# A change to a kernel

A Trainium2 kernel in Tile. Each change is traced through the code before it is run; then its result is given, and at the end why.

## The inputs

From the reference program:

~~~python
kernel_name = 'mk_conv_attn_hybrid_d2_conv_nhwc96_b0d37e'
~~~

The reference program's inputs, by name, type and shape:

~~~text
x: float32 [4, 64, 64, 96]
L0_conv_ln_gamma: float32 [96]
L0_conv_ln_beta: float32 [96]
L0_conv_W_in: float32 [96, 4896]
L0_conv_b_in: float32 [4896]
L0_conv_W_out: float32 [96, 96]
L0_conv_b_out: float32 [96]
L1_attn_Wqkv: float32 [96, 288]
L1_attn_bqkv: float32 [288]
L1_attn_Wff: float32 [96, 96]
L1_attn_bff: float32 [96]
L1_ffn_W1: float32 [384, 96]
L1_ffn_b1: float32 [384]
L1_ffn_W2: float32 [96, 384]
L1_ffn_b2: float32 [96]
~~~

## The kernel

This version passes the check below.

~~~python
from contextlib import ExitStack
import concourse.bass as bass
import concourse.tile as tile
from concourse import mybir
from concourse.masks import make_identity
from concourse._compat import with_exitstack
F32 = mybir.dt.float32
F32R = mybir.dt.float32r
F16 = mybir.dt.float16
F8 = mybir.dt.float8e5
AF = mybir.ActivationFunctionType
ALU = mybir.AluOpType
AX = mybir.AxisListType
P = 128
B, H, W, C = 4, 64, 64, 96
L = H * W
S = 16
CA = C + 1
J = 4
TC = P * J
NCH = L // TC
N = B * NCH
NCG = C // 32
NSH = S // 4
NT = NCG * NSH
G = 32
GR = C // G
HEADS = 6
D = C // HEADS
HID = 4 * C
NK = HID // P
A0, B0, C0 = 3 * C, 3 * C + C * S, 3 * C + 2 * C * S
FRONT = -22
SUMS = -15
FFN0 = 28
ON_POOL = (1, 3, 6, 10)
XBUFS = 14
DRAIN_EVERY = 2
@with_exitstack
def conv_attn_hybrid_kernel(
    ctx: ExitStack,
    tc: tile.TileContext,
    x: bass.AP,
    ln_gamma: bass.AP,
    ln_beta: bass.AP,
    w_in: bass.AP,
    b_in: bass.AP,
    w_out: bass.AP,
    b_out: bass.AP,
    wqkv: bass.AP,
    bqkv: bass.AP,
    wff: bass.AP,
    bff: bass.AP,
    w1: bass.AP,
    b1: bass.AP,
    w2: bass.AP,
    b2: bass.AP,
    out: bass.AP,
):
    nc = tc.nc
    PSUM = bass.MemoryType.PSUM
    ctx.enter_context(tc.manual_schedule())
    const = ctx.enter_context(tc.tile_pool(name="const", bufs=1))
    big = ctx.enter_context(tc.tile_pool(name="big", bufs=2))
    work = ctx.enter_context(tc.tile_pool(name="work", bufs=2))
    small = ctx.enter_context(tc.tile_pool(name="small", bufs=4))
    psum = ctx.enter_context(tc.tile_pool(name="psum", bufs=1, space=PSUM))
    dram = ctx.enter_context(tc.tile_pool(name="dram", bufs=1, space=bass.MemoryType.DRAM))
    BANKS = {"A": 2, "B": 1, "C": 1, "M": 3, "G": 1}
    BUFS = {
        "x": XBUFS, "gx": 2, "z": 2, "xat": 2,
        "xf": 1, "lo": 1, "xs": 2, "xl": 2, "d": 1, "du": 1, "d4": 6, "du4": 6, "gate": 2,
        "bu": 5, "h": 3, "cha": 2, "chb": 3,
        "xn2": 1, "xq": 1, "h16": 1, "hr": 1, "hq": 1, "y16": 1, "yb": 1, "o": 1,
    }
    def bank(tag, shape, name):
        return psum.tile(shape, F32, tag=tag, name=name, bufs=BANKS[tag])
    def sb(tag, shape, dtype, name):
        pool = big if tag in ("x", "gx", "z") else work
        return pool.tile(shape, dtype, tag=tag, name=name, bufs=BUFS[tag])
    x_v = x.rearrange("b h w c -> b (h w c)").rearrange(
        "b (i j p c) -> b i p j c", i=NCH, p=P, j=J
    )
    gx_v = x.rearrange("b h w c -> b (h w c)").rearrange(
        "b (i p j c) -> b i p j c", i=NCH, p=P, j=J
    )
    out_v = out.rearrange("b h w c -> b (h w c)").rearrange(
        "b (i j p c) -> b i p j c", i=NCH, p=P, j=J
    )
    xt, gxt = {}, {}
    def load_x(b, i):
        t = xt[b, i] = sb("x", [P, J, C], F32, f"x_{b}_{i}")
        nc.sync.dma_start(t, x_v[b, i])
    def load_gx(b, i, tag="gx"):
        t = gxt[b, i] = sb(tag, [P, J, C], F32, f"gx_{b}_{i}")
        nc.sync.dma_start(t, gx_v[b, i])
    for i in range(NCH):
        load_gx(0, i, "x")
    def load_raw(tag, c0, n):
        t = sb(tag, [P, n], F32, f"raw{c0}")
        nc.sync.dma_start(t[0:C, :], w_in[:, c0 : c0 + n])
        nc.sync.dma_start(t[C:P, :], w_in[64:C, c0 : c0 + n])
        return t
    raw0 = load_raw("cha", 0, A0)
    raws = [load_raw("chb", c0, C * S) for c0 in (B0, A0)]
    load_x(0, 0)
    raws.append(load_raw("chb", C0, C * S))
    load_x(0, 1)
    gam = const.tile([C, 1], F32, name="gam")
    nc.scalar.dma_start(gam, ln_gamma.unsqueeze(1))
    bet = const.tile([C, 1], F32, name="bet")
    nc.scalar.dma_start(bet, ln_beta.unsqueeze(1))
    b_dug = const.tile([C, 3], F32, name="b_dug")
    for k in range(3):
        nc.scalar.dma_start(b_dug[:, k : k + 1], b_in[k * C : (k + 1) * C].unsqueeze(1))
    brow = sb("bu", [3 * NCG, 32 * S], F32, "brow")
    for k, c0 in enumerate((B0, A0, C0)):
        nc.scalar.dma_start(
            brow[k * NCG : (k + 1) * NCG, :],
            b_in[c0 : c0 + C * S].rearrange("(g n) -> g n", g=NCG),
        )
    w_o = const.tile([CA, C], F32, name="w_o")
    nc.scalar.dma_start(w_o[0:C, :], w_out)
    nc.scalar.dma_start(w_o[C:CA, :], b_out.unsqueeze(0))
    w_qkv = const.tile([CA, 3 * C], F32, name="w_qkv")
    nc.scalar.dma_start(w_qkv[0:C, :], wqkv)
    nc.scalar.dma_start(w_qkv[C:CA, :], bqkv.unsqueeze(0))
    w_ff = const.tile([C, C], F32, name="w_ff")
    nc.scalar.dma_start(w_ff, wff)
    w_qt = const.tile([CA, CA], F32, name="w_qt")
    kvff = const.tile([CA, C], F32, name="kvff")
    nc.scalar.dma_start(kvff[C:CA, :], bff.unsqueeze(0))
    w1_q = const.tile([C, HID], F8, name="w1_q")
    w2_q = const.tile([P, NK, C], F8, name="w2_q")
    b1_q = const.tile([P, NK], F32, name="b1_q")
    b2_q = const.tile([P, C], F32, name="b2_q")
    w1_sb = sb("hq", [P, NK, C], F32, "w1_sb")
    nc.scalar.dma_start(w1_sb, w1.rearrange("(m p) k -> p m k", p=P))
    w2_sb = sb("xn2", [C, HID], F32, "w2_sb")
    nc.scalar.dma_start(w2_sb, w2)
    b1_sb = sb("hr", [NK, P], F32, "b1_sb")
    nc.scalar.dma_start(b1_sb, b1.rearrange("(m p) -> m p", p=P))
    b2_sb = sb("y16", [P, C], F32, "b2_sb")
    nc.scalar.dma_start(b2_sb, b2.partition_broadcast(P))
    ident = const.tile([P, P], F32, name="ident")
    make_identity(nc, ident)
    ones = const.tile([P, P], F32, name="ones")
    nc.gpsimd.memset(ones, 1.0)
    def blocks(name, heads, width, value):
        t = const.tile([C, heads, width], F32, name=name)
        nc.gpsimd.memset(t, value)
        nc.gpsimd.affine_select(
            out=t, in_=t, compare_op=ALU.is_ge, fill=0.0, base=0,
            pattern=[[-width, heads], [0, width]], channel_multiplier=1,
        )
        nc.gpsimd.affine_select(
            out=t, in_=t, compare_op=ALU.is_ge, fill=0.0, base=width - 1,
            pattern=[[width, heads], [0, width]], channel_multiplier=-1,
        )
        return t.rearrange("p h d -> p (h d)")
    third = blocks("third", G, GR, 1.0 / GR)
    mhalf = const.tile([P, J], F32, name="mhalf")
    nc.gpsimd.memset(mhalf, -0.5)
    fold = const.tile([P, 32], F32, name="fold")
    nc.gpsimd.tensor_tensor(fold, ident[:, 0:32], ident[:, 32:64], ALU.add)
    nc.gpsimd.tensor_tensor(fold, fold, ident[:, 64:96], ALU.add)
    nc.gpsimd.tensor_tensor(fold, fold, ident[:, 96:128], ALU.add)
    hmask = blocks("hmask", HEADS, D, D ** -0.5)
    yg = const.tile([CA, TC], F32, name="yg")
    nc.gpsimd.memset(yg[C:CA, :], 1.0)
    xa_t, xal_t = [], []
    for r in range(2):
        t = const.tile([P, J, CA], F32, tag=f"xa{r}", name=f"xa{r}")
        nc.gpsimd.memset(t[:, :, C:CA], 1.0)
        xa_t.append(t)
        t = const.tile([CA, J, P], F32, tag=f"xal{r}", name=f"xal{r}")
        nc.gpsimd.memset(t[C:CA], 1.0)
        xal_t.append(t)
    nc.gpsimd.memset(w_qt[C:CA, :], 0.0)
    nc.gpsimd.memset(w_qt[C:CA, C:CA], 1.0)
    gram_ps = bank("G", [CA, CA], "gram")
    nc.vector.memset(gram_ps, 0.0)
    def split_low(dst, src, engine):
        engine.tensor_tensor(dst[:, 1], src, dst[:, 0].bitcast(F32), ALU.subtract)
    def split_copies(dst):
        v = dst.bitcast(F32)
        nc.sync.dma_start(v[0:64, 2], v[0:64, 0])
        nc.sync.dma_start(v[64:P, 2], v[0:64, 1])
    def project(ps, wt, split):
        xs, xl = split
        for n, mv in enumerate((xs, xs, xl)):
            nc.tensor.matmul(ps, lhsT=wt[:, n], rhs=mv, start=(n == 0), stop=(n == 2))
    w_dug = const.tile([P, 3, 3 * C], F32R, name="w_dug")
    w_bac = [const.tile([P, 3, NCG, NSH * P], F32R, name=f"w_{k}") for k in range(3)]
    b_bac = const.tile([P, NSH, 3, NCG], F32, name="b_bac")
    def cols(k, cg):
        return (
            w_bac[k][:, :, cg].rearrange("k n (s c) -> k n s c", s=S),
            raws[k][:, cg * 32 * S : (cg + 1) * 32 * S].rearrange("k (c s) -> k s c", s=S),
        )
    def high_dug():
        nc.scalar.copy(w_dug[:, 0], raw0)
    def low_dug():
        split_low(w_dug, raw0, nc.gpsimd)
        split_copies(w_dug)
    def high(k):
        for cg in range(NCG):
            dst, src = cols(k, cg)
            nc.scalar.copy(dst[:, 0], src)
    def low(k, cg, engine):
        split_low(*cols(k, cg), engine)
        if cg == NCG - 1:
            split_copies(w_bac[k].rearrange("k n g c -> k n (g c)"))
    def biases():
        row = sb("bu", [3 * NCG, NSH * P], F32, "bias")
        nc.vector.tensor_copy(
            row.rearrange("g (s c) -> g s c", s=S), brow.rearrange("g (c s) -> g s c", s=S)
        )
        ps = bank("M", [P, NSH, 3 * NCG], "bias_ps")
        for sh in range(NSH):
            nc.tensor.transpose(
                ps[:, sh, :], row[:, sh * P : (sh + 1) * P], ident[: 3 * NCG, : 3 * NCG]
            )
        nc.vector.tensor_copy(b_bac.rearrange("p h k g -> p h (k g)"), ps)
    def weights_attention():
        ps = bank("M", [C, CA], "wq_ps")
        nc.tensor.transpose(ps, w_qkv[:, 0:C], ident[:CA, :CA])
        nc.vector.tensor_copy(w_qt[0:C, :], ps)
    def weights_ffn1():
        ps = bank("M", [C, HID], "w1_ps")
        for m in range(NK):
            nc.tensor.transpose(ps[:, m * P : (m + 1) * P], w1_sb[:, m, :], ident)
        nc.vector.tensor_copy(w1_q, ps, saturate=False)
    def weights_ffn2():
        ps = bank("M", [P, NK, C], "w2_ps")
        for m in range(NK):
            nc.tensor.transpose(ps[:, m, :], w2_sb[:, m * P : (m + 1) * P], ident[:C, :C])
        nc.vector.tensor_copy(w2_q, ps, saturate=False)
    def weights_bias():
        ps = bank("M", [P, NK], "b1_ps")
        nc.tensor.transpose(ps, b1_sb, ident[:NK, :NK])
        b1_8 = small.tile([P, NK], F8, tag="b1_8", name="b1_8", bufs=1)
        nc.vector.tensor_copy(b1_8, ps, saturate=False)
        nc.vector.tensor_copy(b1_q, b1_8)
        b2_8 = small.tile([P, C], F8, tag="b2_8", name="b2_8", bufs=1)
        nc.vector.tensor_copy(b2_8, b2_sb, saturate=False)
        nc.vector.tensor_copy(b2_q, b2_8)
    class LayerNorm:
        def __init__(self, eps, nm):
            self.eps, self.nm = eps, nm
        def stats(self, src):
            st = small.tile([P, J, 6], F32, tag="st", name=f"st_{self.nm}")
            self.mv = small.tile([P, J, 2], F32, tag="mv", name=f"mv_{self.nm}")
            for j in range(J):
                nc.vector.bn_stats(st[:, j, :], src[:, j, :])
            for j in range(J):
                nc.vector.bn_aggr(self.mv[:, j, :], st[:, j, :])
        def rstd(self):
            self.r = small.tile([P, J], F32, tag="rstd", name=f"rstd_{self.nm}")
            nc.gpsimd.tensor_scalar(self.r, self.mv[:, :, 1], self.eps, None, ALU.add)
            nc.gpsimd.tensor_tensor(self.r, self.r, mhalf, ALU.pow)
        def shift(self):
            self.nmr = small.tile([P, J], F32, tag="nmr", name=f"nmr_{self.nm}")
            nc.vector.scalar_tensor_tensor(
                self.nmr, self.mv[:, :, 0], -1.0, self.r, ALU.mult, ALU.mult
            )
        def apply(self, dst, src):
            for j in range(J):
                nc.scalar.activation(
                    dst[:, j, 0:C], src[:, j, :], AF.Identity,
                    bias=self.nmr[:, j : j + 1], scale=self.r[:, j : j + 1],
                )
        def apply_vector(self, dst, src):
            for j in range(J):
                nc.vector.tensor_scalar(
                    dst[:, j, 0:C], src[:, j, :], self.mv[:, j, 0:1], self.r[:, j : j + 1],
                    ALU.subtract, ALU.mult,
                )
    steps = {}
    def at(step, fn, *args):
        steps.setdefault(step, []).append((fn, args))
    gn = {}
    class GroupNorm:
        def __init__(self, b):
            self.b = b
            self.mv = small.tile([C, 2], F32, tag="gmv", name=f"gmv_{b}", bufs=2)
        def transpose(self, n, tag, name):
            self.ps = bank(tag, [C, TC], f"{name}_ps_{self.b}_{n}")
            for j in range(J):
                nc.tensor.transpose(
                    self.ps[:, j * P : (j + 1) * P], gxt[self.b, n][:, j, :], ident
                )
        def stats(self, n):
            if n == 0:
                self.st = small.tile([C, NCH, 6], F32, tag="gst", name="gst_0", bufs=1)
            nc.vector.bn_stats(self.st[:, n, :], self.ps)
        def aggregate(self):
            nc.vector.bn_aggr(self.mv, self.st)
        def first(self):
            self.transpose(0, "M", "gc")
            t = small.tile([C, 1], F32, tag="gc", name=f"gc_{self.b}", bufs=2)
            nc.scalar.activation(self.ps, self.ps, AF.Copy, accum_out=t)
            self.c = small.tile([C, 1], F32, tag="gmc", name=f"gmc_{self.b}", bufs=2)
            nc.scalar.activation(self.c, t, AF.Copy, scale=-1.0 / TC)
            self.s = small.tile([C, 2, NCH], F32, tag="gsq", name=f"gsq_{self.b}", bufs=2)
        def sums(self, n):
            self.transpose(n, "M", "gx")
            for k, fn in enumerate((AF.Identity, AF.Square)):
                nc.scalar.activation(
                    self.ps, self.ps, fn, bias=self.c if k == 0 else 0.0,
                    accum_out=self.s[:, k, n : n + 1],
                )
        def moments(self):
            t = small.tile([C, 2], F32, tag="gt", name=f"gt_{self.b}", bufs=2)
            nc.vector.tensor_reduce(t, self.s, AX.X, ALU.add)
            nc.vector.tensor_scalar_mul(t, t, 1.0 / L)
            nc.vector.tensor_tensor(self.mv[:, 0:1], t[:, 0:1], self.c, ALU.subtract)
            nc.vector.tensor_tensor(t[:, 0:1], t[:, 0:1], t[:, 0:1], ALU.mult)
            nc.vector.tensor_tensor(self.mv[:, 1:2], t[:, 1:2], t[:, 0:1], ALU.subtract)
        def mean(self):
            ps = bank("M", [C, 2], f"gm_ps_{self.b}")
            nc.tensor.matmul(ps[:, 0:1], lhsT=third, rhs=self.mv[:, 0:1], start=True, stop=True)
            self.m = small.tile([C, 2], F32, tag="gm", name=f"gm_{self.b}", bufs=2)
            nc.vector.tensor_copy(self.m[:, 0:1], ps[:, 0:1])
            w = small.tile([C, 1], F32, tag="gw", name=f"gw_{self.b}", bufs=2)
            nc.vector.tensor_tensor(w, self.mv[:, 0:1], self.m[:, 0:1], ALU.subtract)
            nc.vector.scalar_tensor_tensor(
                w, w, w, self.mv[:, 1:2], ALU.mult, ALU.add
            )
            self.w = w
        def root(self):
            ps = bank("M", [C, 2], f"gv_ps_{self.b}")
            nc.tensor.matmul(ps[:, 0:1], lhsT=third, rhs=self.w, start=True, stop=True)
            v = small.tile([C, 1], F32, tag="gv", name=f"gv_{self.b}", bufs=2)
            nc.vector.tensor_scalar(v, ps[:, 0:1], 1e-5, None, ALU.add)
            nc.gpsimd.tensor_tensor(self.m[:, 1:2], v, mhalf[0:C, 0:1], ALU.pow)
        def diagonal(self):
            self.dg = sb("o", [C, 2, C], F32, f"gdg_{self.b}")
            for k in range(2):
                nc.scalar.activation(
                    self.dg[:, k, :], ident[0:C, 0:C], AF.Copy, scale=self.m[:, k : k + 1]
                )
        def spread(self):
            ps = bank("M", [P, 2, C], f"gmr_ps_{self.b}")
            nc.tensor.matmul(
                ps.rearrange("p k c -> p (k c)"), lhsT=ones[0:C, :],
                rhs=self.dg.rearrange("p k c -> p (k c)"), start=True, stop=True,
            )
            t = small.tile([P, 2, C], F32, tag="gmr", name=f"gmr_{self.b}", bufs=2)
            nc.scalar.copy(t, ps)
            gn[self.b] = [t[:, k, :].unsqueeze(1).to_broadcast([P, J, C]) for k in range(2)]
    def group_norm(b, s0):
        q = {}
        def make():
            q["g"] = GroupNorm(b)
            q["g"].first()
        def call(name, *args):
            getattr(q["g"], name)(*args)
        when = [s0 + SUMS + NT * n for n in range(NCH)]
        if b == 1:
            when[0:2] = 4, 7
        at(when[0] - 5, load_gx, b, 0)
        at(when[0] - 2, make)
        for n in range(NCH):
            if n:
                at(max(when[n] - 4, when[n - 1]), load_gx, b, n)
            at(when[n], call, "sums", n)
        for n, name in enumerate(("moments", "mean", "root", "diagonal", "spread")):
            at(when[-1] + 1 + n, call, name)
    split, rep, gate = {}, {}, {}
    class Front:
        def __init__(self, b, i):
            self.b, self.i, self.nm = b, i, f"{b}_{i}"
            self.ln = LayerNorm(1e-3, f"c_{self.nm}")
        def centre(self, engine):
            self.t = sb("z", [P, J, C], F32, f"z_{self.nm}")
            engine.tensor_tensor(self.t, xt[self.b, self.i], gn[self.b][0], ALU.subtract)
        def scale(self, engine):
            engine.tensor_tensor(self.t, self.t, gn[self.b][1], ALU.mult)
        def stats(self):
            self.ln.stats(self.t)
        def apply(self):
            self.ln.apply(self.t, self.t)
        def transpose(self):
            self.ps = bank("M", [C, TC], f"xnt_ps_{self.nm}")
            for j in range(J):
                nc.tensor.transpose(self.ps[:, j * P : (j + 1) * P], self.t[:, j, :], ident)
        def high(self):
            self.xf = sb("xf", [C, TC], F32, f"xf_{self.nm}")
            nc.scalar.activation(self.xf, self.ps, AF.Identity, scale=gam, bias=bet)
            self.xs = sb("xs", [P, TC], F32R, f"xs_{self.nm}")
            nc.scalar.copy(self.xs[0:C, :], self.xf)
        def low(self):
            lo = sb("lo", [C, TC], F32R, f"lo_{self.nm}")
            xs, xl = self.xs, sb("xl", [P, TC], F32R, f"xl_{self.nm}")
            nc.vector.tensor_tensor(lo, self.xf, xs[0:C, :].bitcast(F32), ALU.subtract)
            nc.sync.dma_start(xl[0:64, :].bitcast(F32), lo[0:64, :].bitcast(F32))
            nc.sync.dma_start(xl[64:P, :].bitcast(F32), lo[0:64, :].bitcast(F32))
            nc.sync.dma_start(xs[C:P, :].bitcast(F32), lo[64:C, :].bitcast(F32))
            split[self.b, self.i] = xs, xl
        def proj(self, k):
            self.ps = bank("M", [C, TC], f"dug{k}_ps_{self.nm}")
            project(self.ps, w_dug[:, :, k * C : (k + 1) * C], split[self.b, self.i])
        def d_out(self):
            self.d = sb("d", [C, TC], F32, f"d_{self.nm}")
            nc.scalar.activation(self.d, self.ps, AF.Identity, bias=b_dug[:, 2:3])
        def du_out(self):
            self.du = sb("du", [C, TC], F32, f"du_{self.nm}")
            nc.vector.scalar_tensor_tensor(
                self.du, self.ps, b_dug[:, 0:1], self.d, ALU.add, ALU.mult
            )
            for cg in range(NCG):
                for tag, src in (("d4", self.d), ("du4", self.du)):
                    t = sb(tag, [P, TC], F32, f"{tag}_{self.nm}_{cg}")
                    for q in range(4):
                        nc.sync.dma_start(
                            t[q * 32 : (q + 1) * 32, :], src[cg * 32 : (cg + 1) * 32, :]
                        )
                    rep[tag, self.b, self.i, cg] = t
        def gate_out(self):
            gate[self.b, self.i] = sb("gate", [C, TC], F32, f"gate_{self.nm}")
            nc.scalar.activation(
                gate[self.b, self.i], self.ps, AF.Sigmoid, bias=b_dug[:, 1:2]
            )
    def front(b, i, s0):
        f, s = Front(b, i), s0 + FRONT
        if (b, i) not in xt:
            at(s - 3, load_x, b, i)
        at(s, f.centre, nc.gpsimd)
        at(s + 1, f.scale, nc.gpsimd)
        at(s + 2, f.stats)
        at(s + 3, f.ln.rstd)
        at(s + 4, f.ln.shift)
        at(s + 5, f.apply)
        at(s + 8, f.transpose)
        at(s + 9, f.high)
        at(s + 10, f.low)
        at(s + 12, f.proj, 2)
        at(s + 13, f.d_out)
        at(s + 13, f.proj, 0)
        at(s + 14, f.du_out)
        at(s + 20, f.proj, 1)
        at(s + 21, f.gate_out)
    state = {}
    chs = {}
    class Tile:
        def __init__(self, k):
            self.g, self.r = divmod(k, NT)
            self.sh, self.cg = divmod(self.r, NCG)
            self.b, self.i = divmod(self.g, NCH)
            self.nm = f"{self.b}_{self.i}_{self.sh}_{self.cg}"
            self.cols = slice(self.sh * P, (self.sh + 1) * P)
            self.on_pool = self.r in ON_POOL
        def proj(self, tag, wt):
            ps = bank(tag, [P, TC], f"{tag}ps_{self.nm}")
            project(ps, wt[:, :, self.cg, self.cols], split[self.b, self.i])
            return ps
        def bias(self, k):
            return b_bac[:, self.sh, k, self.cg : self.cg + 1]
        def b_proj(self):
            self.b_ps = self.proj("B", w_bac[0])
        def b_copy(self):
            self.bu = sb("bu", [P, TC], F32, f"bu_{self.nm}")
            nc.scalar.activation(self.bu, self.b_ps, AF.Identity, bias=self.bias(0))
        def b_mul(self):
            nc.gpsimd.tensor_tensor(
                self.bu, self.bu, rep["du4", self.b, self.i, self.cg], ALU.mult
            )
        def a_proj(self):
            self.a_ps = self.proj("A", w_bac[1])
        def a_mul(self):
            nc.vector.scalar_tensor_tensor(
                self.a_ps, self.a_ps, self.bias(1), rep["d4", self.b, self.i, self.cg],
                ALU.add, ALU.mult,
            )
        def scan(self):
            self.h = sb("h", [P, TC], F32, f"h_{self.nm}")
            nc.vector.tensor_tensor_scan(
                self.h, self.a_ps, self.bu,
                0.0 if self.i == 0 else state[self.sh, self.cg], ALU.mult, ALU.add,
            )
        def keep(self):
            if self.i < NCH - 1:
                st = small.tile(
                    [P, 1], F32, tag=f"state{self.sh}{self.cg}", name=f"state_{self.nm}", bufs=2
                )
                nc.scalar.copy(st, self.h[:, TC - 1 : TC])
                state[self.sh, self.cg] = st
        def c_proj(self):
            self.c_ps = self.proj("C", w_bac[2])
        def slot(self):
            if self.cg == 0:
                chs[self.g, self.sh] = sb(
                    "chb" if self.sh else "cha", [P, NCG, TC], F32, f"ch_{self.nm}"
                )
            return chs[self.g, self.sh][:, self.cg, :]
        def c_mul(self):
            nc.vector.scalar_tensor_tensor(
                self.slot(), self.c_ps, self.bias(2), self.h, ALU.add, ALU.mult
            )
        def c_copy(self):
            self.ch = self.slot()
            nc.scalar.activation(self.ch, self.c_ps, AF.Identity, bias=self.bias(2))
        def c_mul_pool(self):
            nc.gpsimd.tensor_tensor(self.ch, self.ch, self.h, ALU.mult)
    y_ps = {}
    def gather(g, sh):
        nc.gpsimd.dma_start(chs[g, 0], chs.pop((g, sh)), accum_op=ALU.add)
    def state_sum(g):
        ps = y_ps[g] = bank("M", [C, TC], f"y_ps_{g}")
        todo = [sh for sh in range(NSH) if (g, sh) in chs]
        for sh in todo:
            t = chs.pop((g, sh))
            for cg in range(NCG):
                nc.tensor.matmul(
                    ps[cg * 32 : (cg + 1) * 32, :], lhsT=fold, rhs=t[:, cg, :],
                    start=(sh == todo[0]), stop=(sh == todo[-1]),
                    tile_position=(0, 32 * cg), skip_group_check=True,
                )
    xat = {}
    def tail(b, i, s0):
        nm, g = f"{b}_{i}", b * NCH + i
        v, ln = {}, LayerNorm(1e-5, f"a_{nm}")
        t, xa = xt[b, i], xa_t[i % 2]
        def gated():
            nc.vector.tensor_tensor(yg[0:C, :], y_ps.pop(g), gate.pop((b, i)), ALU.mult)
        def project_out():
            ps = v["ps"] = bank("M", [P, J, C], f"o_ps_{nm}")
            for j in range(J):
                nc.tensor.matmul(
                    ps[:, j, :], lhsT=yg[:, j * P : (j + 1) * P], rhs=w_o, start=True, stop=True
                )
        def residual():
            nc.vector.tensor_tensor(t, v["ps"], t, ALU.add)
        def transpose():
            ps = v["ps"] = bank("M", [C, J, P], f"xat_ps_{nm}")
            for j in range(J):
                nc.tensor.transpose(ps[:, j, :], xa[:, j, 0:C], ident)
        def keep():
            v["xat"] = sb("xat", [C, J, P], F32, f"xat_{nm}")
            nc.scalar.copy(v["xat"], v["ps"])
        def spill():
            d = xat[b, i] = dram.tile([C, J, P], F32, tag="xat", name=f"xatd_{nm}", bufs=NCH + 4)
            nc.sync.dma_start(d, v["xat"])
        def gram():
            for j in range(J):
                nc.tensor.matmul(
                    gram_ps, lhsT=xa[:, j, :], rhs=xa[:, j, :], start=False,
                    stop=(i == NCH - 1 and j == J - 1), skip_group_check=True,
                )
        at(s0 + 5, state_sum, g)
        at(s0 + 6, gated)
        at(s0 + 7, project_out)
        at(s0 + 8, residual)
        at(s0 + 8, ln.stats, t)
        at(s0 + 9, ln.rstd)
        at(s0 + 10, ln.shift)
        at(s0 + 12, ln.apply, xa, t)
        at(s0 + 14, transpose)
        at(s0 + 15, keep)
        at(s0 + 16, spill)
        at(s0 + 20, gram)
    rmat = {}
    def attn_matrix(b, s0):
        v = {}
        def gram_out():
            v["g"] = work.tile([CA, CA], F32, tag="g_sb", name=f"g_sb_{b}", bufs=1)
            nc.vector.tensor_copy(v["g"], gram_ps)
            nc.vector.memset(gram_ps, 0.0)
        def mm(shape, nm, lhsT, rhs):
            v["ps"] = bank("M", shape, f"{nm}_ps_{b}")
            nc.tensor.matmul(v["ps"], lhsT=lhsT, rhs=rhs, start=True, stop=True)
        def gk():
            mm([CA, C], "gk", v["g"], w_qkv[:, C : 2 * C])
            v["gk"] = work.tile([CA, C], F32, tag="gk", name=f"gk_{b}", bufs=1)
            nc.vector.tensor_copy(v["gk"], v["ps"])
        def kv():
            mm([C, C], "kv", w_qkv[:, 2 * C : 3 * C], v["gk"])
            v["kv"] = work.tile([C, C], F32, tag="kv", name=f"kv_{b}", bufs=1)
            nc.vector.tensor_tensor(v["kv"], v["ps"], hmask, ALU.mult)
        def ff():
            mm([C, C], "f", v["kv"], w_ff)
            nc.vector.tensor_copy(kvff[0:C, :], v["ps"])
        def r():
            mm([CA, C], "r", w_qt, kvff)
            rmat[b] = work.tile([CA, C], F32, tag="rmat", name=f"rmat_{b}", bufs=2)
            nc.vector.tensor_copy(rmat[b], v["ps"])
        for n, fn in enumerate((gram_out, gk, kv, ff, r)):
            at(s0 + 21 + n, fn)
    def ffn(b, i, s0, drain):
        nm = f"{b}_{i}"
        v, ln = {}, LayerNorm(1e-5, f"f_{nm}")
        t = xt[b, i]
        def tile_of(tag, drain_tag, shape, dtype, name):
            return sb(drain_tag if drain else tag, shape, dtype, f"{name}_{nm}")
        def fetch():
            v["xa"] = xal_t[i % 2]
            nc.sync.dma_start(v["xa"][0:C], xat.pop((b, i)))
        def attention():
            ps = v["ps"] = bank("A" if drain else "M", [P, J, C], f"a_ps_{nm}")
            for j in range(J):
                nc.tensor.matmul(
                    ps[:, j, :], lhsT=v["xa"][:, j, :], rhs=rmat[b], start=True, stop=True
                )
        def residual():
            nc.vector.tensor_tensor(t, v["ps"], t, ALU.add)
        def apply():
            v["xn"] = tile_of("xn2", "bu", [P, J, C], F32, "xn2")
            (ln.apply_vector if drain else ln.apply)(v["xn"], t)
        def transpose():
            ps = v["ps"] = bank("C" if drain else "M", [C, TC], f"xq_ps_{nm}")
            for j in range(J):
                nc.tensor.transpose(ps[:, j * P : (j + 1) * P], v["xn"][:, j, :], ident)
        def quant_in():
            v["xq"] = tile_of("xq", "h", [C, TC], F8, "xq")
            nc.scalar.activation(v["xq"], v["ps"], AF.Copy, saturate=False)
        def hidden(m):
            v["h", m] = bank("BMM"[m] if drain else "M", [P, TC], f"h_ps{m}_{nm}")
            nc.tensor.matmul(
                v["h", m], lhsT=w1_q[:, m * P : (m + 1) * P], rhs=v["xq"], start=True, stop=True
            )
        def relu(m):
            if m == 0:
                v["hq"] = tile_of("hq", "cha", [P, NK, TC], F8, "hq")
            bias = b1_q[:, m : m + 1]
            if drain:
                if m == 0:
                    v["h16"] = sb("chb", [P, NK, TC], F16, f"h16_{nm}")
                h = v["h16"][:, m, :]
                nc.scalar.copy(h, v["h", m])
                nc.vector.tensor_scalar(h, h, bias, 0.0, ALU.add, ALU.max)
            else:
                h16 = sb("h16", [P, TC], F16, f"h16_{m}_{nm}")
                nc.scalar.copy(h16, v["h", m])
                hr = sb("hr", [P, TC], F16, f"hr_{m}_{nm}")
                nc.scalar.activation(hr, h16, AF.Relu, bias=bias)
                nc.scalar.activation(v["hq"][:, m, :], hr, AF.Copy, saturate=False)
        def quant():
            nc.scalar.activation(v["hq"], v["h16"], AF.Copy, saturate=False)
        def project_out():
            ps = v["ps"] = bank("A" if drain else "M", [P, J, C], f"y2_ps_{nm}")
            for j in range(J):
                for m in range(NK):
                    nc.tensor.matmul(
                        ps[:, j, :], lhsT=v["hq"][:, m, j * P : (j + 1) * P], rhs=w2_q[:, m, :],
                        start=(m == 0), stop=(m == NK - 1),
                    )
        def round_out():
            v["y16"] = tile_of("y16", "d4", [P, J, C], F16, "y16")
            if drain:
                nc.vector.tensor_copy(v["y16"], v["ps"])
            else:
                nc.scalar.copy(v["y16"], v["ps"])
        def bias_out():
            v["yb"] = tile_of("yb", "du4", [P, J, C], F16, "yb")
            nc.gpsimd.tensor_tensor(
                v["yb"], v["y16"], b2_q.unsqueeze(1).to_broadcast([P, J, C]), ALU.add
            )
        def total():
            v["o"] = tile_of("o", "z", [P, J, C], F32, "o")
            nc.gpsimd.tensor_tensor(v["o"], t, v["yb"], ALU.add)
        def store():
            nc.sync.dma_start(out_v[b, i], v["o"])
        if drain:
            plan = [
                (-2, fetch), (0, attention), (1, residual), (2, ln.stats, t), (3, ln.rstd),
                (4, apply), (5, transpose), (5, quant_in),
                (6, hidden, 0), (6, hidden, 1), (6, hidden, 2),
                (7, relu, 0), (7, relu, 1), (7, relu, 2), (8, quant),
                (9, project_out), (9, round_out), (10, bias_out), (11, total), (11, store),
            ]
        else:
            plan = [
                (-4, fetch), (0, attention), (1, residual), (1, ln.stats, t), (2, ln.rstd),
                (3, ln.shift), (6, apply), (8, transpose), (9, quant_in),
                (9, hidden, 0), (10, relu, 0), (11, hidden, 1), (12, relu, 1),
                (13, hidden, 2), (14, relu, 2), (15, project_out), (16, round_out),
                (17, bias_out), (18, total), (19, store),
            ]
        for n, fn, *args in plan:
            at(s0 + n, fn, *args)
    q = GroupNorm(0)
    for n in range(NCH):
        q.transpose(n, "AM"[n % 2], "gx")
        q.stats(n)
    high_dug()
    low_dug()
    q.aggregate()
    q.mean()
    q.root()
    biases()
    high(0)
    q.diagonal()
    q.spread()
    first = Front(0, 0)
    first.centre(nc.vector)
    first.scale(nc.vector)
    first.stats()
    first.ln.rstd()
    low(0, 0, nc.vector)
    first.ln.shift()
    first.apply()
    high(1)
    low(0, 1, nc.gpsimd)
    low(0, 2, nc.vector)
    first.transpose()
    first.high()
    first.low()
    low(1, 0, nc.vector)
    low(1, 1, nc.gpsimd)
    low(1, 2, nc.vector)
    high(2)
    low(2, 0, nc.vector)
    first.proj(2)
    first.d_out()
    first.proj(0)
    first.du_out()
    low(2, 1, nc.vector)
    first.proj(1)
    low(2, 2, nc.vector)
    first.gate_out()
    K = N * NT
    for n, fn in enumerate((weights_attention, weights_ffn1, weights_ffn2, weights_bias)):
        at(NT + 8 + NT * n, fn)
    for b in range(B):
        for i in range(NCH):
            g = b * NCH + i
            s0 = g * NT
            if g:
                front(b, i, s0)
            for n, sh in ((6, 1), (10, 2), (13, 3)):
                if g < N - 1 or sh < NSH - 1:
                    at(s0 + n, gather, g, sh)
            at(s0 + NT, tail, b, i, s0 + NT)
            if b < B - 1:
                s = s0 + NCH * NT + FFN0
                at(s - 4, ffn, b, i, s, False)
            else:
                s = K + 27 + DRAIN_EVERY * i
                at(s - 2, ffn, b, i, s, True)
        if b + 1 < B:
            group_norm(b + 1, b * NCH * NT)
        at((b + 1) * NCH * NT, attn_matrix, b, (b + 1) * NCH * NT)
    def call(step):
        todo = steps.get(step, [])
        n = 0
        while n < len(todo):
            fn, args = todo[n]
            fn(*args)
            n += 1
    tiles = {}
    s = min(steps)
    while s < K or any(n >= s for n in steps):
        if 0 <= s + 3 < K:
            tiles[s + 3] = Tile(s + 3)
            tiles[s + 3].b_proj()
            tiles[s + 3].b_copy()
        if 0 <= s + 1 < K:
            tiles[s + 1].a_proj()
        if 0 <= s < K:
            tiles[s].c_proj()
        if 0 <= s - 1 < K:
            tiles[s - 1].keep()
        if 0 <= s + 2 < K:
            tiles[s + 2].b_mul()
        if 0 <= s - 1 < K and tiles[s - 1].on_pool:
            tiles[s - 1].c_mul_pool()
        if 0 <= s < K:
            tiles[s].scan()
        if 0 <= s + 1 < K:
            tiles[s + 1].a_mul()
        if 0 <= s < K and not tiles[s].on_pool:
            tiles[s].c_mul()
        call(s)
        if 0 <= s < K and tiles[s].on_pool:
            tiles[s].c_copy()
        s += 1
_INS = [
    "x", "L0_conv_ln_gamma", "L0_conv_ln_beta", "L0_conv_W_in", "L0_conv_b_in", "L0_conv_W_out",
    "L0_conv_b_out", "L1_attn_Wqkv", "L1_attn_bqkv", "L1_attn_Wff", "L1_attn_bff", "L1_ffn_W1",
    "L1_ffn_b1", "L1_ffn_W2", "L1_ffn_b2",
]
_OUTS = [((B, H, W, C), "float32")]
def kernel(**inputs):
    import numpy as _np
    import concourse.bacc as _bacc
    import concourse.tile as _tile
    from concourse import mybir as _mybir
    from concourse.bass_utils import run_bass_kernel_spmd as _run
    nc = _bacc.Bacc("TRN2", target_bir_lowering=False, num_devices=1)
    arrays, args = {}, []
    for name in _INS:
        a = _np.ascontiguousarray(inputs[name])
        arrays[f"in_{name}_dram"] = a
        args.append(nc.dram_tensor(f"in_{name}_dram", a.shape, _mybir.dt.from_np(a.dtype), kind="ExternalInput").ap())
    for i, (shape, dtype) in enumerate(_OUTS):
        dt = _mybir.dt.from_np(_np.dtype(dtype))
        args.append(nc.dram_tensor(f"out_{i}_dram", shape, dt, kind="ExternalOutput").ap())
    with _tile.TileContext(nc) as tc:
        conv_attn_hybrid_kernel(tc, *args)
    r = _run(nc, [arrays], core_ids=[0])
    got = tuple(r.results[0][f"out_{i}_dram"] for i in range(len(_OUTS)))
    return got[0]
~~~

## The check

Each version is built for the chip and then run in the instruction-level simulator with its race detector on. The run must end, and the outputs must be finite and agree with the reference within bounds. A version can fail by a data race, a semaphore race, a deadlock, NaN or inf, wrong values, a read of memory that it has not written, or a refusal by the build. The simulator fills memory that was never written with NaN and refuses most reads of bytes that still belong to an earlier tile. Tile gives a tile its slot at its first write; tiles of one tag take their slots in the order in which the code first writes them, while other ready work may be reordered; a deadlock over slots is found when the kernel is built.

## Change 1, to the kernel above

~~~diff
--- before.py
+++ after.py
@@ -31,10 +31,10 @@
 NK = HID // P
 A0, B0, C0 = 3 * C, 3 * C + C * S, 3 * C + 2 * C * S
 FRONT = -22
-SUMS = -15
+SUMS = -16
 FFN0 = 28
 ON_POOL = (1, 3, 6, 10)
-XBUFS = 14
+XBUFS = 15
 DRAIN_EVERY = 2
 @with_exitstack
 def conv_attn_hybrid_kernel(
@@ -68,15 +68,15 @@
     dram = ctx.enter_context(tc.tile_pool(name="dram", bufs=1, space=bass.MemoryType.DRAM))
     BANKS = {"A": 2, "B": 1, "C": 1, "M": 3, "G": 1}
     BUFS = {
-        "x": XBUFS, "gx": 2, "z": 2, "xat": 2,
-        "xf": 1, "lo": 1, "xs": 2, "xl": 2, "d": 1, "du": 1, "d4": 6, "du4": 6, "gate": 2,
+        "x": XBUFS, "gx": 2, "z": 2, "xat": 1,
+        "lo": 1, "xs": 2, "xl": 2, "dd": 1, "rep": 2, "gate": 2,
         "bu": 5, "h": 3, "cha": 2, "chb": 3,
         "xn2": 1, "xq": 1, "h16": 1, "hr": 1, "hq": 1, "y16": 1, "yb": 1, "o": 1,
     }
     def bank(tag, shape, name):
         return psum.tile(shape, F32, tag=tag, name=name, bufs=BANKS[tag])
     def sb(tag, shape, dtype, name):
-        pool = big if tag in ("x", "gx", "z") else work
+        pool = big if tag in ("x", "gx", "z", "rep") else work
         return pool.tile(shape, dtype, tag=tag, name=name, bufs=BUFS[tag])
     x_v = x.rearrange("b h w c -> b (h w c)").rearrange(
         "b (i j p c) -> b i p j c", i=NCH, p=P, j=J
@@ -101,11 +101,14 @@
         nc.sync.dma_start(t[0:C, :], w_in[:, c0 : c0 + n])
         nc.sync.dma_start(t[C:P, :], w_in[64:C, c0 : c0 + n])
         return t
+    load_x(0, 0)
     raw0 = load_raw("cha", 0, A0)
-    raws = [load_raw("chb", c0, C * S) for c0 in (B0, A0)]
-    load_x(0, 0)
-    raws.append(load_raw("chb", C0, C * S))
+    raws = [load_raw("chb", B0, C * S)]
     load_x(0, 1)
+    raws += [load_raw("chb", c0, C * S) for c0 in (A0, C0)]
+    warm = const.tile([P, 1], F32, name="warm")
+    nc.vector.memset(warm, 0.0)
+    nc.scalar.activation(warm, warm, AF.Sigmoid)
     gam = const.tile([C, 1], F32, name="gam")
     nc.scalar.dma_start(gam, ln_gamma.unsqueeze(1))
     bet = const.tile([C, 1], F32, name="bet")
@@ -119,29 +122,6 @@
             brow[k * NCG : (k + 1) * NCG, :],
             b_in[c0 : c0 + C * S].rearrange("(g n) -> g n", g=NCG),
         )
-    w_o = const.tile([CA, C], F32, name="w_o")
-    nc.scalar.dma_start(w_o[0:C, :], w_out)
-    nc.scalar.dma_start(w_o[C:CA, :], b_out.unsqueeze(0))
-    w_qkv = const.tile([CA, 3 * C], F32, name="w_qkv")
-    nc.scalar.dma_start(w_qkv[0:C, :], wqkv)
-    nc.scalar.dma_start(w_qkv[C:CA, :], bqkv.unsqueeze(0))
-    w_ff = const.tile([C, C], F32, name="w_ff")
-    nc.scalar.dma_start(w_ff, wff)
-    w_qt = const.tile([CA, CA], F32, name="w_qt")
-    kvff = const.tile([CA, C], F32, name="kvff")
-    nc.scalar.dma_start(kvff[C:CA, :], bff.unsqueeze(0))
-    w1_q = const.tile([C, HID], F8, name="w1_q")
-    w2_q = const.tile([P, NK, C], F8, name="w2_q")
-    b1_q = const.tile([P, NK], F32, name="b1_q")
-    b2_q = const.tile([P, C], F32, name="b2_q")
-    w1_sb = sb("hq", [P, NK, C], F32, "w1_sb")
-    nc.scalar.dma_start(w1_sb, w1.rearrange("(m p) k -> p m k", p=P))
-    w2_sb = sb("xn2", [C, HID], F32, "w2_sb")
-    nc.scalar.dma_start(w2_sb, w2)
-    b1_sb = sb("hr", [NK, P], F32, "b1_sb")
-    nc.scalar.dma_start(b1_sb, b1.rearrange("(m p) -> m p", p=P))
-    b2_sb = sb("y16", [P, C], F32, "b2_sb")
-    nc.scalar.dma_start(b2_sb, b2.partition_broadcast(P))
     ident = const.tile([P, P], F32, name="ident")
     make_identity(nc, ident)
     ones = const.tile([P, P], F32, name="ones")
@@ -176,6 +156,29 @@
         t = const.tile([CA, J, P], F32, tag=f"xal{r}", name=f"xal{r}")
         nc.gpsimd.memset(t[C:CA], 1.0)
         xal_t.append(t)
+    w_o = const.tile([CA, C], F32, name="w_o")
+    nc.gpsimd.dma_start(w_o[0:C, :], w_out)
+    nc.gpsimd.dma_start(w_o[C:CA, :], b_out.unsqueeze(0))
+    w_qkv = const.tile([CA, 3 * C], F32, name="w_qkv")
+    nc.gpsimd.dma_start(w_qkv[0:C, :], wqkv)
+    nc.gpsimd.dma_start(w_qkv[C:CA, :], bqkv.unsqueeze(0))
+    w_ff = const.tile([C, C], F32, name="w_ff")
+    nc.gpsimd.dma_start(w_ff, wff)
+    w_qt = const.tile([CA, CA], F32, name="w_qt")
+    kvff = const.tile([CA, C], F32, name="kvff")
+    nc.gpsimd.dma_start(kvff[C:CA, :], bff.unsqueeze(0))
+    w1_q = const.tile([C, HID], F8, name="w1_q")
+    w2_q = const.tile([P, NK, C], F8, name="w2_q")
+    b1_q = const.tile([P, NK], F32, name="b1_q")
+    b2_q = const.tile([P, C], F32, name="b2_q")
+    w1_sb = sb("hq", [P, NK, C], F32, "w1_sb")
+    nc.gpsimd.dma_start(w1_sb, w1.rearrange("(m p) k -> p m k", p=P))
+    w2_sb = sb("xn2", [C, HID], F32, "w2_sb")
+    nc.gpsimd.dma_start(w2_sb, w2)
+    b1_sb = sb("hr", [NK, P], F32, "b1_sb")
+    nc.gpsimd.dma_start(b1_sb, b1.rearrange("(m p) -> m p", p=P))
+    b2_sb = sb("y16", [P, C], F32, "b2_sb")
+    nc.gpsimd.dma_start(b2_sb, b2.partition_broadcast(P))
     nc.gpsimd.memset(w_qt[C:CA, :], 0.0)
     nc.gpsimd.memset(w_qt[C:CA, C:CA], 1.0)
     gram_ps = bank("G", [CA, CA], "gram")
@@ -203,10 +206,9 @@
     def low_dug():
         split_low(w_dug, raw0, nc.gpsimd)
         split_copies(w_dug)
-    def high(k):
-        for cg in range(NCG):
-            dst, src = cols(k, cg)
-            nc.scalar.copy(dst[:, 0], src)
+    def high(k, cg):
+        dst, src = cols(k, cg)
+        nc.scalar.copy(dst[:, 0], src)
     def low(k, cg, engine):
         split_low(*cols(k, cg), engine)
         if cg == NCG - 1:
@@ -259,9 +261,8 @@
             self.r = small.tile([P, J], F32, tag="rstd", name=f"rstd_{self.nm}")
             nc.gpsimd.tensor_scalar(self.r, self.mv[:, :, 1], self.eps, None, ALU.add)
             nc.gpsimd.tensor_tensor(self.r, self.r, mhalf, ALU.pow)
-        def shift(self):
             self.nmr = small.tile([P, J], F32, tag="nmr", name=f"nmr_{self.nm}")
-            nc.vector.scalar_tensor_tensor(
+            nc.gpsimd.scalar_tensor_tensor(
                 self.nmr, self.mv[:, :, 0], -1.0, self.r, ALU.mult, ALU.mult
             )
         def apply(self, dst, src):
@@ -314,19 +315,19 @@
             t = small.tile([C, 2], F32, tag="gt", name=f"gt_{self.b}", bufs=2)
             nc.vector.tensor_reduce(t, self.s, AX.X, ALU.add)
             nc.vector.tensor_scalar_mul(t, t, 1.0 / L)
-            nc.vector.tensor_tensor(self.mv[:, 0:1], t[:, 0:1], self.c, ALU.subtract)
-            nc.vector.tensor_tensor(t[:, 0:1], t[:, 0:1], t[:, 0:1], ALU.mult)
-            nc.vector.tensor_tensor(self.mv[:, 1:2], t[:, 1:2], t[:, 0:1], ALU.subtract)
+            nc.gpsimd.tensor_tensor(self.mv[:, 0:1], t[:, 0:1], self.c, ALU.subtract)
+            nc.gpsimd.tensor_tensor(t[:, 0:1], t[:, 0:1], t[:, 0:1], ALU.mult)
+            nc.gpsimd.tensor_tensor(self.mv[:, 1:2], t[:, 1:2], t[:, 0:1], ALU.subtract)
         def mean(self):
             ps = bank("M", [C, 2], f"gm_ps_{self.b}")
             nc.tensor.matmul(ps[:, 0:1], lhsT=third, rhs=self.mv[:, 0:1], start=True, stop=True)
             self.m = small.tile([C, 2], F32, tag="gm", name=f"gm_{self.b}", bufs=2)
             nc.vector.tensor_copy(self.m[:, 0:1], ps[:, 0:1])
             w = small.tile([C, 1], F32, tag="gw", name=f"gw_{self.b}", bufs=2)
-            nc.vector.tensor_tensor(w, self.mv[:, 0:1], self.m[:, 0:1], ALU.subtract)
-            nc.vector.scalar_tensor_tensor(
-                w, w, w, self.mv[:, 1:2], ALU.mult, ALU.add
-            )
+            nc.vector.tensor_tensor(w, self.mv[:, 0:1], ps[:, 0:1], ALU.subtract)
+            engine = nc.gpsimd if self.b else nc.vector
+            engine.tensor_tensor(w, w, w, ALU.mult)
+            engine.tensor_tensor(w, w, self.mv[:, 1:2], ALU.add)
             self.w = w
         def root(self):
             ps = bank("M", [C, 2], f"gv_ps_{self.b}")
@@ -359,11 +360,11 @@
         when = [s0 + SUMS + NT * n for n in range(NCH)]
         if b == 1:
             when[0:2] = 4, 7
-        at(when[0] - 5, load_gx, b, 0)
+        at(when[0] - 7, load_gx, b, 0)
         at(when[0] - 2, make)
         for n in range(NCH):
             if n:
-                at(max(when[n] - 4, when[n - 1]), load_gx, b, n)
+                at(max(when[n] - 7, when[n - 1]), load_gx, b, n)
             at(when[n], call, "sums", n)
         for n, name in enumerate(("moments", "mean", "root", "diagonal", "spread")):
             at(when[-1] + 1 + n, call, name)
@@ -386,14 +387,13 @@
             for j in range(J):
                 nc.tensor.transpose(self.ps[:, j * P : (j + 1) * P], self.t[:, j, :], ident)
         def high(self):
-            self.xf = sb("xf", [C, TC], F32, f"xf_{self.nm}")
-            nc.scalar.activation(self.xf, self.ps, AF.Identity, scale=gam, bias=bet)
+            nc.scalar.activation(self.ps, self.ps, AF.Identity, scale=gam, bias=bet)
             self.xs = sb("xs", [P, TC], F32R, f"xs_{self.nm}")
-            nc.scalar.copy(self.xs[0:C, :], self.xf)
+            nc.scalar.copy(self.xs[0:C, :], self.ps)
         def low(self):
             lo = sb("lo", [C, TC], F32R, f"lo_{self.nm}")
             xs, xl = self.xs, sb("xl", [P, TC], F32R, f"xl_{self.nm}")
-            nc.vector.tensor_tensor(lo, self.xf, xs[0:C, :].bitcast(F32), ALU.subtract)
+            nc.vector.tensor_tensor(lo, self.ps, xs[0:C, :].bitcast(F32), ALU.subtract)
             nc.sync.dma_start(xl[0:64, :].bitcast(F32), lo[0:64, :].bitcast(F32))
             nc.sync.dma_start(xl[64:P, :].bitcast(F32), lo[0:64, :].bitcast(F32))
             nc.sync.dma_start(xs[C:P, :].bitcast(F32), lo[64:C, :].bitcast(F32))
@@ -402,43 +402,52 @@
             self.ps = bank("M", [C, TC], f"dug{k}_ps_{self.nm}")
             project(self.ps, w_dug[:, :, k * C : (k + 1) * C], split[self.b, self.i])
         def d_out(self):
-            self.d = sb("d", [C, TC], F32, f"d_{self.nm}")
-            nc.scalar.activation(self.d, self.ps, AF.Identity, bias=b_dug[:, 2:3])
+            self.dd = sb("dd", [C, 2, TC], F32, f"dd_{self.nm}")
+            nc.scalar.activation(self.dd[:, 0], self.ps, AF.Identity, bias=b_dug[:, 2:3])
+            rep[self.b, self.i] = sb("rep", [P, 2, NCG, TC], F32, f"rep_{self.nm}")
         def du_out(self):
-            self.du = sb("du", [C, TC], F32, f"du_{self.nm}")
             nc.vector.scalar_tensor_tensor(
-                self.du, self.ps, b_dug[:, 0:1], self.d, ALU.add, ALU.mult
-            )
-            for cg in range(NCG):
-                for tag, src in (("d4", self.d), ("du4", self.du)):
-                    t = sb(tag, [P, TC], F32, f"{tag}_{self.nm}_{cg}")
-                    for q in range(4):
-                        nc.sync.dma_start(
-                            t[q * 32 : (q + 1) * 32, :], src[cg * 32 : (cg + 1) * 32, :]
-                        )
-                    rep[tag, self.b, self.i, cg] = t
+                self.dd[:, 1], self.ps, b_dug[:, 0:1], self.dd[:, 0], ALU.add, ALU.mult
+            )
+        def copy(self, k, cg, engine):
+            t = rep[self.b, self.i][:, k, cg]
+            for q in range(4):
+                engine.dma_start(
+                    t[q * 32 : (q + 1) * 32], self.dd[cg * 32 : (cg + 1) * 32, k]
+                )
+        def write(self):
+            self.dr = dram.tile([2, C, TC], F32, tag="dd", name=f"ddd_{self.nm}", bufs=3)
+            nc.sync.dma_start(self.dr.rearrange("k p n -> p k n"), self.dd)
+        def read(self):
+            src = self.dr.rearrange("k (g c) n -> c (k g) n", c=32)
+            t = rep[self.b, self.i].rearrange("p k g n -> p (k g) n")
+            for q in range(4):
+                nc.sync.dma_start(t[q * 32 : (q + 1) * 32], src)
         def gate_out(self):
             gate[self.b, self.i] = sb("gate", [C, TC], F32, f"gate_{self.nm}")
             nc.scalar.activation(
                 gate[self.b, self.i], self.ps, AF.Sigmoid, bias=b_dug[:, 1:2]
             )
-    def front(b, i, s0):
-        f, s = Front(b, i), s0 + FRONT
-        if (b, i) not in xt:
-            at(s - 3, load_x, b, i)
-        at(s, f.centre, nc.gpsimd)
-        at(s + 1, f.scale, nc.gpsimd)
-        at(s + 2, f.stats)
-        at(s + 3, f.ln.rstd)
-        at(s + 4, f.ln.shift)
-        at(s + 5, f.apply)
-        at(s + 8, f.transpose)
-        at(s + 9, f.high)
-        at(s + 10, f.low)
+    def front(b, i, s0, f=None):
+        s = s0 + FRONT
+        if f is None:
+            f = Front(b, i)
+            if (b, i) not in xt:
+                at(s - 3, load_x, b, i)
+            at(s, f.centre, nc.gpsimd)
+            at(s + 1, f.scale, nc.gpsimd)
+            at(s + 2, f.stats)
+            at(s + 3, f.ln.rstd)
+            at(s + 5, f.apply)
+        at(s + 7, f.transpose)
+        at(s + 8, f.high)
+        at(s + 9, f.low)
         at(s + 12, f.proj, 2)
         at(s + 13, f.d_out)
         at(s + 13, f.proj, 0)
         at(s + 14, f.du_out)
+        at(s + 14, f.write)
+        at(s + 15, f.read)
         at(s + 20, f.proj, 1)
         at(s + 21, f.gate_out)
     state = {}
@@ -464,13 +473,13 @@
             nc.scalar.activation(self.bu, self.b_ps, AF.Identity, bias=self.bias(0))
         def b_mul(self):
             nc.gpsimd.tensor_tensor(
-                self.bu, self.bu, rep["du4", self.b, self.i, self.cg], ALU.mult
+                self.bu, self.bu, rep[self.b, self.i][:, 1, self.cg], ALU.mult
             )
         def a_proj(self):
             self.a_ps = self.proj("A", w_bac[1])
         def a_mul(self):
             nc.vector.scalar_tensor_tensor(
-                self.a_ps, self.a_ps, self.bias(1), rep["d4", self.b, self.i, self.cg],
+                self.a_ps, self.a_ps, self.bias(1), rep[self.b, self.i][:, 0, self.cg],
                 ALU.add, ALU.mult,
             )
         def scan(self):
@@ -554,7 +563,6 @@
         at(s0 + 8, residual)
         at(s0 + 8, ln.stats, t)
         at(s0 + 9, ln.rstd)
-        at(s0 + 10, ln.shift)
         at(s0 + 12, ln.apply, xa, t)
         at(s0 + 14, transpose)
         at(s0 + 15, keep)
@@ -646,13 +654,13 @@
                         start=(m == 0), stop=(m == NK - 1),
                     )
         def round_out():
-            v["y16"] = tile_of("y16", "d4", [P, J, C], F16, "y16")
+            v["y16"] = tile_of("y16", "xs", [P, J, C], F16, "y16")
             if drain:
                 nc.vector.tensor_copy(v["y16"], v["ps"])
             else:
                 nc.scalar.copy(v["y16"], v["ps"])
         def bias_out():
-            v["yb"] = tile_of("yb", "du4", [P, J, C], F16, "yb")
+            v["yb"] = tile_of("yb", "xl", [P, J, C], F16, "yb")
             nc.gpsimd.tensor_tensor(
                 v["yb"], v["y16"], b2_q.unsqueeze(1).to_broadcast([P, J, C]), ALU.add
             )
@@ -672,7 +680,7 @@
         else:
             plan = [
                 (-4, fetch), (0, attention), (1, residual), (1, ln.stats, t), (2, ln.rstd),
-                (3, ln.shift), (6, apply), (8, transpose), (9, quant_in),
+                (5, apply), (7, transpose), (8, quant_in),
                 (9, hidden, 0), (10, relu, 0), (11, hidden, 1), (12, relu, 1),
                 (13, hidden, 2), (14, relu, 2), (15, project_out), (16, round_out),
                 (17, bias_out), (18, total), (19, store),
@@ -683,42 +691,54 @@
     for n in range(NCH):
         q.transpose(n, "AM"[n % 2], "gx")
         q.stats(n)
-    high_dug()
-    low_dug()
     q.aggregate()
     q.mean()
     q.root()
+    high_dug()
     biases()
-    high(0)
     q.diagonal()
     q.spread()
-    first = Front(0, 0)
+    low_dug()
+    first, second = Front(0, 0), Front(0, 1)
     first.centre(nc.vector)
     first.scale(nc.vector)
     first.stats()
     first.ln.rstd()
-    low(0, 0, nc.vector)
-    first.ln.shift()
+    for cg in range(NCG):
+        high(0, cg)
     first.apply()
-    high(1)
-    low(0, 1, nc.gpsimd)
-    low(0, 2, nc.vector)
+    for cg in range(NCG):
+        low(0, cg, nc.vector)
+    second.centre(nc.gpsimd)
+    second.scale(nc.gpsimd)
+    high(1, 0)
     first.transpose()
     first.high()
     first.low()
+    second.stats()
+    second.ln.rstd()
+    high(1, 1)
+    high(1, 2)
     low(1, 0, nc.vector)
-    low(1, 1, nc.gpsimd)
+    low(1, 1, nc.vector)
+    second.apply()
     low(1, 2, nc.vector)
-    high(2)
-    low(2, 0, nc.vector)
+    for cg in range(NCG):
+        high(2, cg)
     first.proj(2)
     first.d_out()
+    first.copy(0, 0, nc.sync)
+    low(2, 0, nc.vector)
     first.proj(0)
     first.du_out()
+    first.copy(1, 0, nc.scalar)
+    first.proj(1)
+    first.gate_out()
     low(2, 1, nc.vector)
-    first.proj(1)
     low(2, 2, nc.vector)
-    first.gate_out()
+    for cg in (1, 2):
+        first.copy(0, cg, nc.sync)
+        first.copy(1, cg, nc.sync)
     K = N * NT
     for n, fn in enumerate((weights_attention, weights_ffn1, weights_ffn2, weights_bias)):
         at(NT + 8 + NT * n, fn)
@@ -727,8 +747,8 @@
             g = b * NCH + i
             s0 = g * NT
             if g:
-                front(b, i, s0)
-            for n, sh in ((6, 1), (10, 2), (13, 3)):
+                front(b, i, s0, second if g == 1 else None)
+            for n, sh in ((7, 1), (10, 2), (13, 3)):
                 if g < N - 1 or sh < NSH - 1:
                     at(s0 + n, gather, g, sh)
             at(s0 + NT, tail, b, i, s0 + NT)
~~~

### Trace

1. The hunks, in order.
   - `SUMS` -15 to -16, `XBUFS` 14 to 15.
   - Tags `xf`, `d`, `du`, `d4`, `du4` go. `dd` (1) and `rep` (2, pool `big`) arrive. `xat` goes to 1 buffer, `xs` stays at 2.
   - Prologue loads are reordered, `warm` is added, and later weights load on the gpsimd queue.
   - `high(k, cg)` works per group. `rstd` also makes `nmr` on gpsimd. `moments` and `mean` move partly to gpsimd. `load_gx` is earlier.
   - `Front.high` and `Front.low` work in the PSUM bank. d/du replication goes through `copy`, or `write`/`read` over DRAM.
   - `front` offsets: transpose 7, high 8, low 9. The FFN has apply 5, transpose 7, quant_in 8. Drain `y16`/`yb` use `xs`/`xl`.
   - The prologue prepares `second`. Gather 1 moves to step 7.

2. Space, in bytes per partition.
   - const: 73864, of which `w_bac` is 55296.
   - big: 15·1536 + 2·1536 + 2·1536 + 2·12288 = 53760.
   - work: about 78212. small: about 3970 with padding.
   - The total is about 209800 against about 208 KiB, within 5 KiB, so the difference from the passing code is taken too. Removed: 12·2048 (d4, du4), 2·2048 (d, du), 2048 (xf), 2048 (one xat). Added: 24576, 4096, 1536, 4. The net is 2556 bytes less, so space closes.

3. Are all parts of `rep` written before reading? For tile group 0, `copy` runs for (0,0), (1,0), (0,1), (1,1), (0,2), (1,2), which is all six. For later groups, `read` copies `c (k g) n`. The k stride is 96·512 = 3·(32·512), so `(k g)` is one regular dim of 6, and four 32-partition blocks fill 128. For g=1, s=-10: write at 4, read at 5, first `b_mul` of tile 12 at step 10. Closed.

4. Does the main loop still start early enough? With `second` given, front(1) registers first at -10+7 = -3. Group norm 1 loads at 4-7 = -3. So `min(steps)` is -3, and `s + 3` is 0, so tile 0 gets its `b_proj`. Closed exactly.

5. Group norm. For b=1, `when` is 4, 7, 8, 20, ..., 68, and loads fall at -3, 4, 7, 13, each before its sum. `spread` runs at 73 and the first centre of batch 1 at 96-22 = 74. Closed. `mean` reads one PSUM input on vector, and the gpsimd operations touch only SBUF. `third`, `mv` and `c` are written before use.

6. `high` activates `self.ps` in place on ScalarE in fp32, which is a legal 4-byte PSUM write. `low` takes one PSUM and one SBUF input on VectorE. Values equal the old `xf` path. The gpsimd `scalar_tensor_tensor` has SBUF operands only; the Trainium skill does not say that this form is refused.

7. x slots: the load of g is at 12g-25. The last reader of g-15 is `total`, at 12(g-15)+96+28+18 = 12g-38. Closed. `gate`, `z`, `rep`: `rep` of g is written at 12g-7, and the last use of g-2 is `a_mul` at 12(g-2)+10 = 12g-14. Closed. Drain `y16` and `yb` live one or two steps in two-slot tags that are idle by then.

8. Does `xs` have a slot at its new time? `self.xs = sb("xs", ...)` is written by `high` at s0-22+8 = s0-14. There are two slots, so it needs the tile of g-2. That tile's last reader is `c_proj` of tile 12(g-2)+11, at step s0-13. For g=2 the write comes at step 10 and the last read at step 11. Before the change `high` ran at step 11, inside `call(s)`, after `c_proj` of that step. The order is now inverted.

9. Is the inversion only a stall? Step 10 for g=2:
   - ScalarE, inside `call(10)`: `nc.scalar.copy(self.xs[0:C, :], self.ps)` waits for xs(0) to be released.
   - ScalarE, after `call(10)`: `tiles[s].c_copy()` for tile 10, since 10 is in `ON_POOL`. It stands behind that copy.
   - TensorE, step 11: `c_proj` of tile 11 needs the bank of tag "C" (`bufs` 1), held by tile 10 until `c_copy` reads it.
   - xs(0) is released only after that `c_proj`.

   So the xs copy waits on `c_proj(11)`, which waits on `c_copy(10)`, which waits in ScalarE's strict FIFO behind the xs copy: a cycle. It breaks only if the scheduler lifts `c_copy(10)` over the copy. `ctx.enter_context(tc.manual_schedule())` suggests that the written order is kept, but its body is not printed.

10. PSUM tag "M", 3 banks. Step 215 holds `xnt_ps` of g=19 (from 213, now until `low` at 215) and `dug1_ps` of g=18 (from 214 until `gate_out` at 215). ffn(7) writes `xq_ps` at 208+7 = 215, the third "M" tile of that step. `attn_matrix(1)` runs `kv` at 192+23 = 215, a fourth. The old code freed the front's bank at `high` and transposed the FFN a step later, giving at most three. If `kv` gets the xnt bank, its matmul and its vector multiply wait for `low`. If it gets `gate_out`'s bank it only stalls.

11. Remaining places. `xl` in `low` is written at s0-13, after that step's `c_proj`, so it is in order. `chb`: gather 1 at step 7 leaves at most two slots live. `xat` with one slot: keep at 15, spill at 16, next keep at 27. `dd`: written at s0-9, read by `write` at s0-8 and free for the next group. In the prologue each `high(k, cg)` precedes its `low(k, cg)`.

12. Weighing. Values, space and coverage close. The first fault met is the `xs` slot at step 10, repeated for each later group, and the "M" bank at step 215 comes second. Both likely bite if each engine keeps its written order; a scheduler that moves ready work past the blocked write would let the kernel pass. The passing code kept `xs` and "M" at exactly their limits in written order. The forecast is a slot deadlock found at build, held with moderate confidence.

Verdict before the run: it deadlocks (chance of passing: 42 in 100).

### Result

The version was refused by the build.

~~~text
ValueError: I-284: Engine Pool is invalid for TensorScalarPtr instruction. Must be DVE. A scalar_tensor_tensor runs only on the Vector engine (DVE), and the compiler refuses the program. Use nc.vector.scalar_tensor_tensor
  line 820, in kernel: conv_attn_hybrid_kernel(tc, *args)
  line 706, in conv_attn_hybrid_kernel: first.ln.rstd()
  line 265, in rstd: nc.gpsimd.scalar_tensor_tensor(
~~~

## Trying a fix

The message says that I-284 refuses `TensorScalarPtr` on engine Pool: a `scalar_tensor_tensor` runs only on DVE. The call chain is line 820, then `first.ln.rstd()` at line 706, then `nc.gpsimd.scalar_tensor_tensor(` at line 265. The change set this off when it dropped `shift` and moved its negated product of mean and `self.r` from `nc.vector` into `rstd` on `nc.gpsimd`. Step 6 saw the form and let it through by checking only that its operands are in SBUF. A repair has to supply the same `nmr` from forms that Pool accepts. The engine name alone could go back, but the change means to keep this chain on Pool. So the product is split into a `tensor_scalar` and a `tensor_tensor`, both already used on Pool in the passing kernel. No other `scalar_tensor_tensor` is on `nc.gpsimd`; the one in `mean` was already split.

~~~diff
--- before.py
+++ after.py
@@ -263,7 +263,6 @@
             nc.gpsimd.tensor_tensor(self.r, self.r, mhalf, ALU.pow)
             self.nmr = small.tile([P, J], F32, tag="nmr", name=f"nmr_{self.nm}")
-            nc.gpsimd.scalar_tensor_tensor(
-                self.nmr, self.mv[:, :, 0], -1.0, self.r, ALU.mult, ALU.mult
-            )
+            nc.gpsimd.tensor_scalar(self.nmr, self.mv[:, :, 0], -1.0, None, ALU.mult)
+            nc.gpsimd.tensor_tensor(self.nmr, self.nmr, self.r, ALU.mult)
         def apply(self, dst, src):
             for j in range(J):
~~~

Both new forms stand in `rstd` already, on the same shapes, and multiplying by -1.0 is exact, so `nmr` keeps its value and no tile is added. The build should get past line 265. It stopped before the main loop, so the cycle of step 9, over the `xs` slot at step 10, and the "M" banks at step 215 were never put to the test. If the written order is kept, a slot deadlock shows next. Chance of passing: 42 in 100.

The patched version deadlocked.

~~~text
DeadlockException: Deadlock detected!
Tile xs_0_2_760 (needed by I-761, InstTensorCopy from kernel.py::391) is waiting for a slot of tag 'xs' of pool 'work' (bufs=2); all of that tag's slots are held by xs_0_0_308, xs_0_1_414.
Tile Cps_0_0_3_2_773 (needed by I-774, InstMatmult from kernel.py::195) is waiting for a slot of tag 'C' of pool 'psum' (bufs=1); all of that tag's slots are held by Cps_0_0_3_1_744.
If the tiles on a line above must be live at the same time, raise bufs= for their tag or give some of them another tag.
  line 818, in kernel: with _tile.TileContext(nc) as tc:
~~~

### A second try, on top of the first

The first fault is gone: the Pool refusal no longer shows, and a deadlock it hid does. `xs_0_2_760`, first written by `nc.scalar.copy(self.xs[0:C, :], self.ps)`, waits for a slot held by `xs_0_0_308` and `xs_0_1_414`; `Cps_0_0_3_2_773`, tile 11's C projection, waits for bank "C", held by tile 10's `Cps_0_0_3_1_744`. Steps 8 and 9 found this cycle. Moving `f.high` from s + 9 to s + 8 puts the copy in step 10, before `c_copy` of tile 10 on ScalarE; that would free the bank for tile 11, whose projection is the last reader of `xs_0_0_308`. The repair can cut the copy's wait on group g - 2. Moving `f.high` back would do, but a third `xs` slot keeps the earlier timing. `xl` needs none: `low` writes it in step 11, after that projection.

~~~diff
--- before.py
+++ after.py
@@ -70,5 +70,5 @@
     BUFS = {
         "x": XBUFS, "gx": 2, "z": 2, "xat": 1,
-        "lo": 1, "xs": 2, "xl": 2, "dd": 1, "rep": 2, "gate": 2,
+        "lo": 1, "xs": 3, "xl": 2, "dd": 1, "rep": 2, "gate": 2,
         "bu": 5, "h": 3, "cha": 2, "chb": 3,
         "xn2": 1, "xq": 1, "h16": 1, "hr": 1, "hq": 1, "y16": 1, "yb": 1, "o": 1,
~~~

With three slots, `xs` of g at step 12g - 14 needs the tile of g - 3, last read at 12g - 25. The slot costs 2048 bytes against step 2's 2556 saved, so space stays about 500 below the passing kernel. The "M" bank at step 215 remains: `gate_out` and `low` stand before `kv` in the written order, so at most a stall is likely, not a cycle. A race or another hidden slot order is the remaining risk. Chance of passing: 77 in 100.

The patched version passed the check.

The run confirms that both patches together build and pass, though not on a chip, and that the "M" banks at step 215 end in no deadlock. Both cure their fault, and in space they give up only 2048 bytes per partition. Calling `f.high` at `s + 9` instead was not run. The first cause says step 6 passed the form "by checking only that its operands are in SBUF"; that step also leaned on finding no stated refusal.

## Why change 1 failed

The builder states the rule: `scalar_tensor_tensor` runs only on the Vector engine. In the first passing kernel every one was issued on `nc.vector`, which protected it.

The second rule is about slots. When an engine keeps its written order, as under `manual_schedule`, and the last use of an old tile depends on an instruction written later on that engine, a write there that waits for that tile's slot can close a cycle. In the first passing kernel `high` ran after that step's `c_proj`, the last reader of the tile whose slot it took.

On a chip. The build refuses this version, so no program exists and nothing reaches a chip.

The trace in hindsight. Step 6 met the refused instruction and took finding no stated refusal for permission. The printed code gave a warning. The earlier kernel never issues `scalar_tensor_tensor` outside `nc.vector`. The same diff breaks the one in `mean` into two `engine.tensor_tensor` calls exactly where `engine = nc.gpsimd if self.b else nc.vector` may choose gpsimd.

Steps 8 and 9 hold: once the refusal was mended, the build deadlocked on the two tiles of their cycle. Step 12 is false where it calls this slot the first fault met, since the build stops earlier, in the prologue. Its forecast of a slot deadlock describes the second fault. Its sentence that both the slot and the "M" banks bite is not borne out for the "M" banks.

Step 10's "M" tiles at step 215 stand unchanged in the patched version, with `low` and `gate_out` written before `kv`. That version passes, so the pressure there is no fatal cycle.

To carry over. When a change moves an instruction from `nc.vector` to `nc.gpsimd`, check that the builder accepts that instruction on Pool, not only that its operands are in SBUF. A `scalar_tensor_tensor` is refused there, while `tensor_scalar` and `tensor_tensor` with SBUF operands build in this kernel. When a write moves a step earlier, check also whether the last reader of the tile whose slot it takes is still written before it. If it is not, see whether that reader is, or depends on through any engine, the write itself or an instruction written after it on the write's own engine; if so, the wait for that slot can close a cycle.
